# A change to a kernel

A Trainium2 kernel in raw Bass. Each change is traced through the code before it is run; then its result is given, and at the end why.

## The inputs

The reference program's inputs, by name, type and shape:

~~~text
x: float32 [16, 512, 64, 64]
L0_conv_K_w: float32 [49, 512]
L0_conv_K_b: float32 [49]
L0_conv_conv0_w: float32 [512, 512]
L0_conv_conv0_b: float32 [512]
L0_conv_ln_w: float32 [512, 7, 7]
L0_conv_ln_b: float32 [512, 7, 7]
L0_conv_conv1_w: float32 [512, 512]
L0_conv_conv1_b: float32 [512]
L1_conv_weights1: float32 [64, 64, 64, 64]
L1_conv_weights2: float32 [64, 64, 64, 64]
~~~

## The kernel

This version passes the check below. Parts that the changes do not touch are left out, as marked.

~~~python
import numpy as np
from contextlib import ExitStack
import concourse.bass as bass
from concourse import mybir
from concourse.alu_op_type import AluOpType as ALU
F32 = mybir.dt.float32
ACT = mybir.ActivationFunctionType
AX = mybir.AxisListType
P = 128
B, C, H, W = 16, 512, 64, 64
HW = H * W
K = 7
TAPS = K * K
PAD = K // 2
T = C // P
GN_EPS = 1e-5
LN_EPS = 1e-5
GN_CH = 16
EROWS = 8
KBLK = H // EROWS + 1
WP = W + 2 * PAD
ERUN = KBLK * WP
XCH = EROWS * ERUN
COPIES = 4
LOADED = 2
QCH = P // (COPIES * EROWS)
QUADS = P // (QCH * EROWS)
SLOTS = QCH * QUADS
G = C // SLOTS
JQ = 2
BAND = 3 * EROWS - 1
BROW = COPIES * BAND * JQ
WIN = 2 * EROWS * JQ
XR = 4
WR = 4
GH = G // 2
TK = 64
# ... lines 38 to 62 stand in the diff
        def sb(name, shape):
            return ctx.enter_context(nc.sbuf_tensor(name, shape, F32))
        def sem(name):
            return ctx.enter_context(nc.semaphore(name))
        xt = sb("xt", [P, T, HW])
        xp = sb("xp", [P, EROWS, KBLK, WP])
        z = sb("z", [P, HALF])
        e_t = sb("e_t", [P, 2, NB])
        x_t = sb("x_t", [P, 2, C])
        kw = sb("kw", [P, T, TK])
        kws = sb("kws", [P, T, TK])
        kb2 = sb("kb2", [P, 1])
        c0 = sb("c0", [P, T, C])
        c1 = sb("c1", [P, T, C])
        c0b = sb("c0b", [P, T])
        c1b = sb("c1b", [P, T])
        lnw = sb("lnw", [P, T, TAPS])
        lnb = sb("lnb", [P, T, TAPS])
        ident = sb("ident", [P, P])
        group_avg = sb("group_avg", [P, P])
        all_avg = sb("all_avg", [P, P])
        peer = sb("peer", [P, P])
# ... lines 85 to 87 left out
        step_mask = sb("step_mask", [P, G])
# ... lines 89 to 108 left out
        fmask = sb("fmask", [P, T, G])
        bandw = sb("bandw", [P, T, COPIES, BAND, JQ])
        cbias = sb("cbias", [P, G])
        xs = sb("xs", [P, XR, QUADS, ERUN])
        bands = sb("bands", [P, G * QUADS, WIN])
        ws = sb("ws", [P, WR, QUADS, 2, QCH, WIN // 2])
        ch_mask = sb("ch_mask", [P, QCH])
        stage = sb("stage", [P, 2, 2, NB])
        def bank(name):
            return ctx.enter_context(nc.psum_tensor(name, [P, NB], F32))
        conv_ps = [bank("conv_ps0"), bank("conv_ps1")]
        turn_ps = [bank("turn_ps0"), bank("turn_ps1")]
        eturn_ps = bank("eturn_ps")
        taps_ps = bank("taps_ps")
        small_ps = bank("small_ps")
        bias_ps = bank("bias_ps")
        mean_ps, var_ps = small_ps[:, 0:T], small_ps[:, T:2 * T]
        zb_ps, peer_ps, tot_ps = small_ps[:, 8:9], small_ps[:, 10:11], small_ps[:, 12:13]
        lnm_ps, lnv_ps = small_ps[:, 14:15], small_ps[:, 16:17]
        fil_ps = small_ps[:, 32:32 + T * TAPS].rearrange("p (t k) -> p t k", t=T)
        fil2_ps = small_ps[:, 256:256 + T * TAPS].rearrange("p (t k) -> p t k", t=T)
        consts_in = sem("consts_in")
        x_in_s = [sem(f"x_loaded{t}") for t in range(T)]
        x_padded = sem("x_padded")
        pads_set = sem("pads_set")
        xp_stored = sem("xp_stored")
        band_stored = sem("band_stored")
        bands_in = [sem("bands_in0"), sem("bands_in1")]
        expanded = sem("expanded")
        xs_in = [sem(f"xs_in{i}") for i in range(XR)]
        xs_clear = sem("xs_clear")
        shifted = sem("shifted")
        step_done = sem("step_done")
        evacuated = sem("evacuated")
        stored = [sem("stored0"), sem("stored1")]
        passed = sem("passed")
        pool_passed = sem("pool_passed")
        sp_passed = sem("sp_passed")
        dve_step = sem("dve_step")
        act_root = sem("act_root")
        act_exp = sem("act_exp")
        act_eturn = sem("act_eturn")
        s_stat = sem("s_stat")
        s_dev = sem("s_dev")
        s_var = sem("s_var")
        s_kws = sem("s_kws")
        s_z = sem("s_z")
        s_zmax = sem("s_zmax")
        s_nzmax = sem("s_nzmax")
        s_rsum = sem("s_rsum")
        s_xt = sem("s_xt")
        s_tapsn = sem("s_tapsn")
        s_fil = sem("s_fil")
        s_fmv = sem("s_fmv")
        s_lndev = sem("s_lndev")
        s_lnvar = sem("s_lnvar")
        s_relu = sem("s_relu")
        s_fmask = sem("s_fmask")
        s_band = sem("s_band")
        cbias_set = sem("cbias_set")
# ... lines 169 to 174 stand in the diff
            if batches > peeled:
                with eng.Fori(0, batches - peeled) as b:
                    body(b)
            for b in range(max(batches - peeled, 0), batches):
                body(b)
        def plan(b):
            if b is None:
                return False, 0
            if isinstance(b, int) and b == batches - 1:
                return True, None
            return True, b + 1
        @block.sync
        def _(sp):
            for dst, src in ((kw, kw_t), (kb2, k_b), (c0, c0_t), (c1, c1_t), (c0b, c0_b), (c1b, c1_b),
                             (lnw, ln_w), (lnb, ln_b), (ident, consts["ident"]), (group_avg, consts["group_avg"]),
                             (all_avg, consts["all_avg"]), (peer, consts["peer"]), (both, consts["both"]),
                             (fold, consts["fold"]), (slot_sel, consts["slot_sel"]), (step_mask, consts["step_mask"]),
                             (ch_mask, consts["ch_mask"])):
                sp.dma_start(dst[:], src).then_inc(consts_in, 16)
            sp.wait_ge(xs_clear, 1)
            def load_bands(b, h):
                if not (isinstance(b, int) and b == 0):
                    sp.wait_ge(expanded, b * (2 * G) - 2 * G + 2 * GH * (h + 1) + 2)
                    sp.sem_inc(sp_passed, 1)
                sp.wait_ge(band_stored, b * (16 * T) + 16 * T)
                sp.sem_inc(sp_passed, 1)
                for j in range(COPIES):
                    for ch in range(QCH):
                        off = (GH * h * SLOTS + ch) * BROW + j * BAND * JQ
                        row = band[b, off:off + WIN]
                        src = bass.AP(row.tensor, row.offset, [[JQ, EROWS], [QCH * BROW, GH * QUADS], [1, WIN]])
                        p0 = (j * QCH + ch) * EROWS
                        sp.dma_start(bands[p0:p0 + EROWS, GH * QUADS * h:GH * QUADS * (h + 1), :], src
                                     ).then_inc(bands_in[h], 16)
            def load_step(b, g):
                sp.wait_ge(step_done, b * G + g + 1)
                img = xpad[b, g * SLOTS * XCH:(g + 1) * SLOTS * XCH].rearrange("(q p w) -> p q w", q=QUADS, w=ERUN)
# ... lines 212 to 218 stand in the diff
                        load_bands(b, 1)
                    if g == BANDS_IN and not last:
                        load_bands(b + 1, 0)
            load_bands(0, 0)
            with sp.Fori(0, batches - 1) as b:
                batch(b, False)
            batch(batches - 1, True)
        @block.gpsimd
# ... lines 227 to 235 stand in the diff
                pool.wait_ge(step_done, b * G + g + 1 + XR - WR)
                for s in range(2):
                    lo = (1 - s) * EROWS * JQ
                    win = bands[:, QUADS * g:QUADS * (g + 1), lo:lo + WIN // 2]
# ... lines 240 to 263 stand in the diff
                        dst = band[b].rearrange("(g s w) -> s g w", g=G, s=SLOTS)[4 * t:4 * t + 4]
                        pool.dma_start(dst, bandw[:, t].rearrange("p j u q -> p (j u q)")).then_inc(band_stored, 16)
# ... lines 266 to 281 stand in the diff
            act.wait_ge(consts_in, NCONST)
# ... lines 283 to 295 stand in the diff
                if g == 0:
                    act.wait_ge(pe_step["cbias"], b + 1)
                    nc.scalar.copy(cbias[:], bias_ps[:, 0:G]).then_inc(cbias_set, 1)
                    act.wait_ge(cbias_set, b + 1)
                if g % 2 == 0:
                    act.wait_ge(stored[s], b * (16 * EROWS * G // 4) + 16 * EROWS * (g // 4) + 16)
                nc.scalar.activation(stage[:, s, g % 2, :], conv_ps[g % 2][:], ACT.Identity,
                                     bias=cbias[:, g:g + 1]).then_inc(evacuated, 1)
                if g % 2:
                    act.wait_ge(evacuated, b * G + g + 1 + 2)
                    img = y_out[b].rearrange("(s g) (k e) w -> e s g k w", g=G, e=EROWS)
                    for e in range(EROWS):
                        act.dma_start(img[e, :, g - 1:g + 1], stage[e::EROWS, s].rearrange("p g (k w) -> p g k w", w=W)
                                      ).then_inc(stored[s], 16)
            def prep_at(b, g):
                if g in XP_AT:
                    pad_copy(b, XP_AT[g])
                if g == ROOT_AT:
                    act.wait_ge(s_var, b + 1)
                    nc.scalar.activation(root[:], var[:], ACT.Sqrt).then_inc(act_root, 1)
                if g == EXP_AT:
                    act.wait_ge(s_nzmax, b + 1)
                    nc.scalar.activation(z[:], z[:], ACT.Exp, bias=nzmax[:, 0:1], accum_out=esum[:, 0:1]).then_inc(act_exp, 1)
                if g in ETURN_AT:
                    r = ETURN_AT.index(g)
                    act.wait_ge(pe_step["eturn"], 4 * b + r + 1)
                    if r >= 2:
                        act.wait_ge(pe_step["taps"], b * 16 + 4 * (r - 1))
                    nc.scalar.copy(e_t[:, r % 2, :], eturn_ps[:]).then_inc(act_eturn, 1)
# ... lines 325 to 327 left out
            def body(b):
                conv, a = plan(b)
                for g in range(G):
                    if conv:
                        evacuate(b, g)
                    if a is not None:
                        prep_at(a, g)
            over_batches(act, body)
            for s in range(2):
                act.wait_ge(stored[s], batches * 16 * EROWS * G // 4 + 16)
        @block.vector
        def _(dve):
            dve.wait_ge(consts_in, NCONST)
            dve.wait_ge(xs_clear, 2)
            v = nc.vector
            n = [0]
            base = [0]
            def done(ins):
                ins.then_inc(dve_step, 1)
                n[0] += 1
            def settle():
                dve.wait_ge(dve_step, base[0] + n[0])
            def shift(b, g):
                half = LOADED * QCH * EROWS
                dve.wait_ge(xs_in[g % XR], b * (16 * LOADED * G // XR) + 16 * LOADED * (g // XR + 1))
                v.tensor_copy(xs[half:2 * half, g % XR, :, 0:ERUN - LOADED], xs[0:half, g % XR, :, LOADED:ERUN]
                              ).then_inc(shifted, 1)
# ... lines 355 to 361 stand in the diff
                dve.sem_inc(passed, 1)
                for t in range(T):
                    done(v.bn_aggr(mv[:, t, :], stats[:, t].rearrange("p i s -> p (i s)")))
                settle()
# ... lines 366 to 372 stand in the diff
                settle()
                done(v.tensor_tensor(dev[:], dev[:], dev[:], ALU.mult))
                settle()
                v.tensor_tensor(dev[:], dev[:], mv[:, :, 1], ALU.add).then_inc(s_dev, 1)
            def group_var(b):
                dve.wait_ge(pe_step["var"], b + 1)
                v.tensor_scalar(var[:], var_ps, GN_EPS, None, ALU.add).then_inc(s_var, 1)
            def group_rstd(b):
                dve.wait_ge(act_root, 2 * b + 1)
                done(v.reciprocal(rstd[:], root[:]))
                settle()
                done(v.tensor_tensor(newt[:], rstd[:], rstd[:], ALU.mult))
                dve.wait_ge(s_var, b + 1)
                settle()
                done(v.tensor_tensor(newt[:], newt[:], var[:], ALU.mult))
                settle()
                done(v.tensor_scalar(newt[:], newt[:], -0.5, 1.5, ALU.mult, ALU.add))
                settle()
                done(v.tensor_tensor(rstd[:], rstd[:], newt[:], ALU.mult))
                settle()
                for t in range(T):
                    done(v.tensor_scalar(kws[:, t, :], kw[:, t, :], rstd[:, t:t + 1], None, ALU.mult))
                settle()
                dve.sem_inc(s_kws, 1)
            def logit_bias(b):
                dve.wait_ge(pe_step["zbias"], b + 1)
                done(v.tensor_tensor(zbias[:], kb2[:], zb_ps, ALU.subtract))
                settle()
            def logits(b, i):
                dve.wait_ge(pe_step["logits"], 4 * b + i + 1)
                v.tensor_scalar(z[:, i * NB:(i + 1) * NB], turn_ps[i % 2][:], zbias[:, 0:1], None, ALU.add).then_inc(s_z, 1)
            def logit_max(b):
                dve.wait_ge(s_z, 4 * b + 4)
                v.tensor_reduce(zmax[:], z[:], AX.X, ALU.max).then_inc(s_zmax, 1)
            def peer_max(b):
                dve.wait_ge(pe_step["peer"], b + 1)
# ... lines 409 to 411 left out
            def total(b):
                dve.wait_ge(pe_step["total"], b + 1)
                v.reciprocal(rsum[:], tot_ps).then_inc(s_rsum, 1)
            def turned(b, k):
                for i in (2 * k, 2 * k + 1):
                    dve.wait_ge(pe_step["xturn"], 32 * b + i + 1)
                    if k:
                        dve.wait_ge(pe_step["taps"], 16 * b + k)
                    v.tensor_copy(x_t[:, i % 2, :], turn_ps[i % 2][:]).then_inc(s_xt, 1)
            def normalise(b):
                dve.wait_ge(pe_step["taps"], 16 * b + 16)
                dve.wait_ge(s_rsum, b + 1)
                v.tensor_scalar(taps_n[:], taps_ps[:], rsum[:, 0:1], None, ALU.mult).then_inc(s_tapsn, 1)
            def taps(b):
                dve.wait_ge(pe_step["fold"], b + 1)
# ... lines 427 to 430 left out
                dve.sem_inc(s_fil, 1)
            def conv0(b):
                dve.wait_ge(pe_step["conv0"], b + 1)
# ... lines 434 to 437 left out
                dve.sem_inc(passed, 1)
                v.bn_aggr(fmv[:], fstat[:]).then_inc(s_fmv, 1)
            def ln_mean(b):
                dve.wait_ge(pe_step["lnm"], b + 1)
# ... lines 442 to 448 left out
            def ln_var(b):
                dve.wait_ge(pe_step["lnv"], b + 1)
# ... lines 451 to 471 left out
            def conv1(b):
                dve.wait_ge(pe_step["conv1"], b + 1)
# ... lines 474 to 482 left out
                rows = fil[:].rearrange("p t (i j) -> p t i j", j=K)
                for j in range(K):
                    done(v.tensor_copy(bandw[:, :, j % COPIES, EROWS + 1:EROWS + 1 + K, j // COPIES], rows[:, :, :, j]))
                settle()
                dve.sem_inc(s_band, 1)
# ... lines 488 to 494 left out
                dve.sem_inc(s_fmask, 1)
            pieces = {f.__name__: f for f in (group_mean, group_var, group_rstd, logit_bias, logit_max, peer_max, total,
# ... lines 497 to 499 left out
            for i in range(16):
                pieces[f"turned{i}"] = lambda b, i=i: turned(b, i)
            chunks = T * HW // NB
            per_step = chunks // (G - STATS_AT)
            def body(b):
                conv, a = plan(b)
                if a is None:
                    more = False
                else:
                    more = not (isinstance(a, int) and a == batches - 1)
                    n[0], base[0] = 0, a * DVE_STEPS + chunks + T
                for g in range(G):
                    if conv and g + AHEAD < G:
                        shift(b, g + AHEAD)
                    elif a is not None and g + AHEAD >= G:
                        shift(a, g + AHEAD - G)
                    if a is not None:
                        for name in DVE_AT.get(g, ()):
                            pieces[name](a)
                    if more and g >= STATS_AT:
                        for i in range(per_step):
                            stats_of(a + 1, per_step * (g - STATS_AT) + i)
                        if g == G - 1:
                            stats_end(a + 1)
                if more:
                    assert n[0] == DVE_STEPS, n
            for i in range(chunks):
                stats_of(0, i)
            stats_end(0)
            over_batches(dve, body, peeled=2)
        @block.tensor
        def _(pe):
# ... lines 532 to 552 stand in the diff
            def var_(b):
                pe.wait_ge(s_dev, b + 1)
                mm(var_ps, group_avg[:], dev[:], start=True, stop=True).then_inc(pe_step["var"], 1)
            def logit_bias(b):
                pe.wait_ge(s_kws, b + 1)
                for h in range(2):
                    for t in range(T):
                        ins = mm(zb_ps[TK * h:TK * h + TK], kws[:, t, :], mean[:, t:t + 1], start=t == 0, stop=t == T - 1)
                ins.then_inc(pe_step["zbias"], 1)
            def logits(b, i):
                if i >= 2:
                    pe.wait_ge(s_z, 4 * b + i - 1)
                else:
                    pe.wait_ge(s_xt, 32 * b)
                for t in range(T):
                    for h in range(2):
                        ins = mm(turn_ps[i % 2][TK * h:TK * h + TK, :], kws[:, t, :],
                                 xt[:, t, HALF * h + NB * i:HALF * h + NB * (i + 1)], start=t == 0, stop=t == T - 1)
                ins.then_inc(pe_step["logits"], 1)
            def peer_max(b):
                pe.wait_ge(s_zmax, b + 1)
                mm(peer_ps, peer[:], zmax[:], start=True, stop=True).then_inc(pe_step["peer"], 1)
            def total(b):
                pe.wait_ge(act_exp, b + 1)
                mm(tot_ps, both[:], esum[:], start=True, stop=True).then_inc(pe_step["total"], 1)
            def gather(b, i):
                if i < 16 and i % 4 == 0:
                    if i:
                        pe.wait_ge(act_eturn, 4 * b + i // 4)
                    for k in range(4):
                        ins = nc.tensor.transpose(eturn_ps[:, k * P:(k + 1) * P], z[:, (i + k) * P:(i + k + 1) * P], ident[:])
                    ins.then_inc(pe_step["eturn"], 1)
                if i < 16:
                    for h in range(2):
                        if i:
                            pe.wait_ge(s_xt, 32 * b + 2 * (i - 1) + h + 1)
                        elif h == 0:
                            pe.wait_ge(s_z, 4 * b + 4)
                        for t in range(T):
                            ins = nc.tensor.transpose(turn_ps[h][:, t * P:(t + 1) * P],
                                                      xt[:, t, HALF * h + P * i:HALF * h + P * (i + 1)], ident[:])
                        ins.then_inc(pe_step["xturn"], 1)
                if i:
# ... lines 596 to 600 left out
                    for h in range(2):
                        pe.wait_ge(s_xt, 32 * b + 2 * k + h + 1)
                        lhs = e_t[:, (k // 4) % 2, (k % 4) * P + TK * h:(k % 4) * P + TK * h + TK]
                        ins = mm(taps_ps[TK * h:TK * h + TK, :], lhs, x_t[:, h, :], start=k == 0, stop=k == 15)
                    ins.then_inc(pe_step["taps"], 1)
            def taps(b):
                pe.wait_ge(s_tapsn, b + 1)
                for t in range(T):
                    ins = mm(fil_ps[:, t, :], taps_n[:, t * P:(t + 1) * P], fold[:], start=t == 0, stop=t == T - 1,
                             skip_group_check=True)
                ins.then_inc(pe_step["fold"], 1)
            def dense(b, weights, src, dst, ready, signal):
                pe.wait_ge(ready, b + 1)
                for o in range(T):
                    for t in range(T):
                        ins = mm(dst[:, o, :], weights[:, t, o * P:(o + 1) * P], src[:, t, :], start=t == 0, stop=t == T - 1)
                ins.then_inc(signal, 1)
            def ln_mean(b):
                pe.wait_ge(s_fmv, b + 1)
                mm(lnm_ps, all_avg[:], fmv[:, 0:1], start=True, stop=True).then_inc(pe_step["lnm"], 1)
            def ln_var(b):
                pe.wait_ge(s_lndev, b + 1)
                mm(lnv_ps, all_avg[:], ln_s[:, 1:2], start=True, stop=True).then_inc(pe_step["lnv"], 1)
            def bias_fold(b):
                pe.wait_ge(s_fmask, b + 1)
                if not (isinstance(b, int) and b == 0):
                    pe.wait_ge(cbias_set, b)
                for t in range(T):
                    ins = mm(bias_ps[:, 0:G], slot_sel[:, t, :], fmask[:, t, :], start=t == 0, stop=t == T - 1)
                ins.then_inc(pe_step["cbias"], 1)
            steps = {"mean": mean_, "var": var_, "logit_bias": logit_bias, "peer_max": peer_max, "total": total,
                     "taps": taps, "ln_mean": ln_mean, "ln_var": ln_var, "bias_fold": bias_fold,
                     "conv0": lambda b: dense(b, c0, fil, fil2_ps, s_fil, pe_step["conv0"]),
                     "conv1": lambda b: dense(b, c1, fil0, fil_ps, s_relu, pe_step["conv1"])}
            for i in range(4):
                steps[f"logits{i}"] = lambda b, i=i: logits(b, i)
            for i in range(17):
                steps[f"gather{i}"] = lambda b, i=i: gather(b, i)
# ... lines 639 to 649 stand in the diff
    i = np.arange(P)
    f = np.float32
    group_avg = (i[:, None] // GN_CH == i[None] // GN_CH).astype(f) / f(GN_CH)
    peer = (i[:, None] == (i[None] + TK) % P).astype(f)
    fold = np.zeros((P, TAPS), f)
    for h in range(2):
        fold[TK * h + np.arange(TAPS), np.arange(TAPS)] = 1
    slot_sel = np.zeros((P, T, P), f)
    for t in range(T):
        slot_sel[:, t, :] = (4 * t + i[:, None] // G == i[None] // EROWS)
    step_mask = (i[:, None] % G == np.arange(G)[None]).astype(f)
    ident = np.eye(P, dtype=f)
    ch_mask = (i[:, None] // EROWS % QCH == np.arange(QCH)[None]).astype(f)
    return {"ch_mask": ch_mask, "ident": ident, "group_avg": group_avg, "all_avg": np.full((P, P), 1 / P, f), "peer": peer,
            "both": ident + peer, "fold": fold, "slot_sel": slot_sel, "step_mask": step_mask}
def layer0_layouts(K_w, K_b, c0_w, c0_b, ln_w, ln_b, c1_w, c1_b):
    def taps(a):
        return a.reshape(*a.shape[:-1], K, K)[..., ::-1, :].reshape(a.shape)
    def rows(a):
        return np.ascontiguousarray(a.reshape(T, P, -1).transpose(1, 0, 2))
    kw_t = np.zeros((C, TK), np.float32)
    kw_t[:, :TAPS] = taps(K_w.T)
    k_b = np.zeros((2, TK), np.float32)
    k_b[:, :TAPS] = taps(K_b)
    return {"kw_t": rows(kw_t), "k_b": k_b.reshape(P, 1), "c0_t": rows(c0_w.T), "c1_t": rows(c1_w.T),
            "c0_b": rows(c0_b)[:, :, 0], "c1_b": rows(c1_b)[:, :, 0],
            "ln_w": rows(taps(ln_w.reshape(C, TAPS))), "ln_b": rows(taps(ln_b.reshape(C, TAPS)))}
FCH = 64
HALFK = H // 2 + 1
SGRP = FCH // GN_CH
RI = 2
SPEC = W * RI
KQ = 16
def forward(nc, y_out, spec, consts, batches):
    with ExitStack() as ctx:
        def sb(name, shape):
            return ctx.enter_context(nc.sbuf_tensor(name, shape, F32))
        def sem(name):
            return ctx.enter_context(nc.semaphore(name))
        img = sb("img", [P, 2, FCH, W])
# ... lines 690 to 702 left out
        h_ps = [ctx.enter_context(nc.psum_tensor(f"h_ps{i}", [P, NB], F32)) for i in range(2)]
        w_ps = [ctx.enter_context(nc.psum_tensor(f"w_ps{i}", [P, NB], F32)) for i in range(2)]
# ... lines 705 to 719 left out
        NW = HALFK // 3
        STEPS = 20
        block = ctx.enter_context(nc.Block())
        def pairs(eng, body):
            with eng.Fori(0, batches // 2) as i:
# ... lines 725 to 727 left out
        def _(sp):
            for dst, src in ((half_avg, consts["half_avg"]), (fh, consts["fh"]), (fw, consts["fw"])):
                sp.dma_start(dst[:], src).then_inc(consts_in, 16)
            def body(b, k, b0):
                sp.wait_ge(img_used, b + 1)
                for blk in range(2):
                    lo = blk * (C - FCH)
                    sp.dma_start(img[FCH * blk:FCH * (blk + 1), k], y_out[b, lo:lo + FCH].rearrange("c h w -> h c w")
# ... lines 736 to 738 left out
        def _(pool):
            def body(b, k, b0):
# ... lines 741 to 743 left out
                pool.sem_inc(spec_free, 1)
            pairs(pool, body)
        @block.vector
        def _(dve):
            v = nc.vector
            counts = []
            def body(b, k, b0):
                n = [0]
                def done(ins):
                    ins.then_inc(dve_step, 1)
# ... lines 754 to 758 left out
                size = GN_CH * W
# ... lines 760 to 763 left out
                dve.sem_inc(passed, 1)
# ... lines 765 to 767 left out
                dve.sem_inc(s_stat, 1)
# ... lines 769 to 792 left out
                for g in range(SGRP):
                    part = flat[:, size * g:size * (g + 1)]
                    v.tensor_scalar(part, part, mean[:, g:g + 1], rstd[:, g:g + 1], ALU.subtract, ALU.mult).then_inc(s_norm, 1)
# ... lines 796 to 802 left out
            dve.sem_inc(xh_done, 2)
            dve.sem_inc(s_norm, 1)
            dve.sem_inc(spec_free, 2)
# ... lines 806 to 808 left out
        def _(act):
            act.sem_inc(zh_done, 2)
            def body(b, k, b0):
                act.wait_ge(s_var, b + 1)
                nc.scalar.activation(root[:], var[:], ACT.Sqrt).then_inc(s_root, 1)
                for i in range(NH):
# ... lines 815 to 817 left out
                    src = h_ps[i % 2][:, 0:4 * 2 * HALFK].rearrange("p (c g k) -> p c g k", c=4, g=2)
                    nc.scalar.copy(zh[:, k, :, 4 * i:4 * i + 4, :].rearrange("p g c k -> p c g k"), src).then_inc(zh_done, 1)
            pairs(act, body)
        @block.tensor
        def _(pe):
            mm = nc.tensor.matmul
            pe.wait_ge(consts_in, 48)
            pe.sem_inc(img_used, 2)
            def body(b, k, b0):
                pe.wait_ge(s_stat, b + 1)
                mm(s_ps[:, 0:SGRP], half_avg[:], mv[:, :, 0], start=True, stop=True).then_inc(pe_mean, 1)
                pe.wait_ge(s_dev, b + 1)
                mm(s_ps[:, SGRP:2 * SGRP], half_avg[:], dev[:], start=True, stop=True).then_inc(pe_var, 1)
                pe.wait_ge(s_norm, b * SGRP + SGRP + 1)
                for i in range(NH):
                    pe.wait_ge(zh_done, b * NH + i + 1)
                    for c in range(4):
                        for r in range(RI):
                            ins = mm(h_ps[i % 2][FCH * r:FCH * r + FCH, 2 * HALFK * c:2 * HALFK * (c + 1)],
                                     img[:, k, 4 * i + c, :], fh[:, r, :], start=True, stop=True)
                    ins.then_inc(h_done, 1)
                pe.wait_ge(h_done, b * NH + NH)
                pe.sem_inc(img_used, 1)
                pe.wait_ge(zh_done, b * NH + NH + 2)
                for i in range(NW):
                    pe.wait_ge(xh_done, b * NW + i + 1)
                    for j in range(3):
                        lhs = zh[:, k].rearrange("p g c k -> p (g c) k")[:, :, 3 * i + j]
                        ins = mm(w_ps[(k * NW + i) % 2][:, SPEC * j:SPEC * (j + 1)], lhs, fw[:], start=True, stop=True)
                    ins.then_inc(w_done, 1)
            pe.sem_inc(w_done, 1)
            pairs(pe, body)
def mix(nc, w1, w2, spec, mixed, cols, consts, batches):
    with ExitStack() as ctx:
        def sb(name, shape):
            return ctx.enter_context(nc.sbuf_tensor(name, shape, F32))
        def sem(name):
            return ctx.enter_context(nc.semaphore(name))
        rows_a = sb("rows_a", [P, 2, FCH, 2 * W])
        rows_b = sb("rows_b", [P, 2, FCH, 2 * W])
        even = sb("even", [P, 2, KQ, 2 * FCH])
        xk = sb("xk", [P, 2, batches, W, RI])
        xr = sb("xr", [P, 2, W, RI, batches])
        yk = sb("yk", [P, W // 4, P])
        yt = sb("yt", [P, batches * P])
        zt = sb("zt", [P, batches * P])
        gw = sb("gw", [P, P])
        m_ps = [ctx.enter_context(nc.psum_tensor(f"m_ps{i}", [P, NB], F32)) for i in range(2)]
# ... lines 866 to 871 left out
        turned = sem("m_turned")
# ... lines 873 to 882 left out
        NC = batches * P // NB
        RB = RI * batches
# ... lines 885 to 891 left out
        def _(sp):
            sp.dma_start(gw[:], consts["gw"]).then_inc(consts_in, 16)
            for blk, w in ((0, w1), (1, w2)):
                sp.dma_start(rows_a[FCH * blk:FCH * (blk + 1), 1, :, 0:W], w[:, :, 0, :]).then_inc(w0_in, 16)
            def load_rows(kx, ring):
                for blk, w in ((0, w1), (1, w2)):
                    part = slice(FCH * blk, FCH * (blk + 1))
                    sp.dma_start(rows_a[part, ring].rearrange("p o (r w) -> p o r w", r=2), w[:, :, bass.ds(kx, 2), :]
                                 ).then_inc(w_in[ring], 16)
                    sp.dma_start(rows_b[part, ring].rearrange("p o (r w) -> p o r w", r=2), w[:, :, bass.ds(H - 1 - kx, 2), :]
# ... lines 902 to 909 left out
            with sp.Fori(0, HALFK // 4 - 1) as i:
                for j in range(4):
# ... lines 912 to 915 left out
                    sp.wait_ge(turned, kx)
                    load_spec(kx + 1, j % 2)
                    sp.wait_ge(y_out, kx * 128)
                    sp.sem_inc(passed, 1)
                    sp.wait_ge(c_done, kx * NC)
                    load_mixed(kx - 1)
            for kx in range(HALFK - 4, HALFK + 1):
# ... lines 923 to 925 left out
                if kx + 1 < HALFK:
                    sp.wait_ge(turned, kx)
                    load_spec(kx + 1, (kx + 1) % 2)
                sp.wait_ge(y_out, kx * 128)
                sp.sem_inc(passed, 1)
# ... lines 931 to 933 left out
        def _(dve):
# ... lines 935 to 937 left out
            def body(kx, par, ring, first):
                a_row, b_row = (0, 1) if first else (1, 0)
                a, bb = rows_a[:, ring], rows_b[:, ring]
                if isinstance(kx, int):
                    dve.wait_ge(w0_in, 32)
                    bb, b_row = a, 0
                elif first:
                    dve.wait_ge(w_in[ring], 16 * (kx - 1 - 2 * ring) + 64)
                a = a[:, :, W * a_row:W * (a_row + 1)]
                bb = bb[:, :, W * b_row:W * (b_row + 1)]
                for i in range(W // KQ):
                    dve.wait_ge(mixed_done, 4 * kx + i + 3)
                    for blk in range(2):
                        part = slice(FCH * blk, FCH * (blk + 1))
                        out = even[part, i % 2, :, FCH * blk:FCH * (blk + 1)].rearrange("p k o -> p o k")
                        top = W - KQ * i
                        if i == 0:
                            v.tensor_tensor(out[:, :, 0:1], a[part, :, 0:1], bb[part, :, 0:1], ALU.add).then_inc(even_parts, 1)
                            v.tensor_tensor(out[:, :, 1:KQ], a[part, :, 1:KQ], bb[part, :, W - KQ + 1:W][:, :, ::-1], ALU.add
                                            ).then_inc(even_parts, 1)
                        else:
                            v.tensor_tensor(out, a[part, :, KQ * i:KQ * (i + 1)], bb[part, :, top - KQ + 1:top + 1][:, :, ::-1],
                                            ALU.add).then_inc(even_parts, 1)
                    dve.wait_ge(even_parts, 10 * kx + 2 * i + 4)
                    dve.sem_inc(even_done, 1)
            frequencies(dve, body)
        @block.scalar
        def _(act):
            act.sem_inc(y_copied, 2)
            act.sem_inc(c_copied, 2)
            def turn(kx, par):
                act.wait_ge(xk_in[par], (kx - par) * 8 + 16)
                act.wait_ge(mixed_done, 4 * kx)
                nc.scalar.copy(xr[:, par], xk[:, par].rearrange("p b k r -> p k r b")).then_inc(turned, 1)
            def mix_out(kx):
                for i in range(4):
# ... lines 974 to 976 left out
                    nc.scalar.copy(yk[:, 4 * i:4 * i + 4].rearrange("p s c -> p (s c)"), m_ps[i % 2][:]
                                   ).then_inc(y_copied, 1)
                act.wait_ge(y_copied, 4 * kx + 4 + 2)
                dst = mixed[kx].rearrange("(s q r) b c -> q r b s c", q=4, r=RI)
                for q in range(4):
                    for r in range(RI):
                        p0 = q * 32 + r * batches
                        act.dma_start(dst[q, r], yk[p0:p0 + batches]).then_inc(y_out, 16)
            def inverse_out(kx):
                for i in range(NC):
# ... lines 987 to 989 left out
                    nc.scalar.copy(zt[:, NB * i:NB * (i + 1)], c_ps[i % 2][:]).then_inc(c_copied, 1)
                act.wait_ge(c_copied, kx * NC + NC + 2)
                dst = cols.rearrange("w r b c -> w r (b c)")
                act.dma_start(dst[:, kx, :], zt[0:W]).then_inc(z_out, 16)
                im = H + (kx > 0) if isinstance(kx, int) and kx in (0, HALFK - 1) else H // 2 + kx
                act.dma_start(dst[:, im, :], zt[W:2 * W]).then_inc(z_out, 16)
# ... lines 996 to 1012 left out
        def _(pe):
            mm = nc.tensor.matmul
            pe.wait_ge(consts_in, 16)
            pe.wait_ge(cleared, 1)
            pe.sem_inc(mixed_done, 4)
            pe.sem_inc(c_done, NC)
            def products(kx, par):
                pe.wait_ge(turned, kx + 1)
                for i in range(4):
                    pe.wait_ge(even_done, 4 * kx + i + 1)
                    pe.wait_ge(y_copied, 4 * kx + i + 1)
                    for s in range(4):
                        for q in range(4):
                            kw = 16 * i + 4 * s + q
                            lhs = xr[:, par, kw].rearrange("p r b -> p (r b)")
                            ins = mm(m_ps[i % 2][32 * q:32 * q + RB, P * s:P * (s + 1)], lhs, even[:, i % 2, kw % KQ, :],
                                     start=True, stop=True)
                    ins.then_inc(mixed_done, 1)
            def inverse(kx):
                pe.wait_ge(yt_in, 16 * kx + 16)
                for i in range(NC):
                    pe.wait_ge(c_copied, kx * NC + i + 1)
                    mm(c_ps[i % 2][:], gw[:], yt[:, NB * i:NB * (i + 1)], start=True, stop=True).then_inc(c_done, 1)
# ... lines 1036 to 1041 left out
def backward(nc, y_out, cols, consts, batches):
    with ExitStack() as ctx:
        def sb(name, shape):
            return ctx.enter_context(nc.sbuf_tensor(name, shape, F32))
        def sem(name):
            return ctx.enter_context(nc.semaphore(name))
        zb = sb("zb", [P, 2, W // 2, P])
        xb = sb("xb", [P, 2, HW])
        gh = sb("gh", [P, P])
        ps = [ctx.enter_context(nc.psum_tensor(f"d_ps{i}", [P, NB], F32)) for i in range(4)]
# ... lines 1052 to 1057 left out
        ND = W // 2 // 4
        block = ctx.enter_context(nc.Block())
        def pairs(eng, body):
            with eng.Fori(0, batches // 2) as i:
# ... lines 1062 to 1064 left out
        def _(sp):
            sp.dma_start(gh[:], consts["gh"]).then_inc(consts_in, 16)
            for k in range(2):
                sp.sem_inc(outs[k], 16)
            def body(b, k, b0):
                src = cols[:, 0:H, b, :].rearrange("(u v) r c -> v r u c", v=2)
                for v in range(2):
                    if v == 0:
                        sp.wait_ge(added, b * ND - ND + 4 + 2 * ND)
                    sp.dma_start(zb[H * v:H * (v + 1), k], src[v]).then_inc(zb_in[k], 16)
                sp.wait_ge(outs[k], b0 * 16 + 16)
                for blk in range(2):
                    lo = blk * (C - FCH)
                    sp.dma_start(xb[FCH * blk:FCH * (blk + 1), k], y_out[b, lo:lo + FCH].rearrange("c h w -> c (h w)")
# ... lines 1079 to 1081 left out
        def _(pe):
            pe.wait_ge(consts_in, 16)
            def body(b, k, b0):
                pe.wait_ge(zb_in[k], b0 * 16 + 32)
                for i in range(ND):
                    pe.wait_ge(added, b * ND + i + 1 + 2 * ND)
                    for j in range(4):
                        ins = nc.tensor.matmul(ps[i % 4][:, P * j:P * (j + 1)], zb[:, k, 4 * i + j, :], gh[:], start=True, stop=True)
                    ins.then_inc(d_done, 1)
            pairs(pe, body)
        @block.vector
        def _(dve):
            dve.sem_inc(added, 4 + 2 * ND)
            def body(b, k, b0):
                dve.wait_ge(xb_in[k], b0 * 16 + 32)
                img = xb[:, k].rearrange("p (h w) -> p w h", w=W)
# ... lines 1098 to 1103 left out
        def _(act):
            def body(b, k, b0):
                act.wait_ge(added, b * ND + ND + 4 + 2 * ND)
                for blk in range(2):
                    lo = blk * (C - FCH)
                    act.dma_start(y_out[b, lo:lo + FCH].rearrange("c h w -> c (h w)"), xb[FCH * blk:FCH * (blk + 1), k]
                                  ).then_inc(outs[k], 16)
            pairs(act, body)
            for k in range(2):
                act.wait_ge(outs[k], 16 * batches + 16)
def layer1_constants():
# ... lines 1115 to 1123 left out
    fw = np.zeros((RI, W, W, RI))
    fw[0, :, :, 0], fw[1, :, :, 0], fw[0, :, :, 1], fw[1, :, :, 1] = cos, sin, -sin, cos
    gw = np.zeros((W, RI, RI, W))
    gw[:, 0, 0], gw[:, 1, 0], gw[:, 0, 1], gw[:, 1, 1] = cos, -sin, sin, cos
    rows = np.zeros((H, H))
    rows[:HALFK] = 2 * cos[:HALFK]
    rows[0] /= 2
    rows[HALFK - 1] /= 2
    rows[HALFK:] = -2 * sin[1:HALFK - 1]
    rows /= 2 * HW
    gh = np.zeros((2, H, 2, H))
    gh[0, :, 0], gh[1, :, 1] = rows, rows
    half = np.zeros((P, P))
    half[:FCH, :FCH] = half[FCH:, FCH:] = 1 / FCH
    return {"half_avg": half.astype(f), "fh": fh.reshape(P, RI, 2 * HALFK).astype(f), "fw": fw.reshape(P, SPEC).astype(f),
            "gw": gw.reshape(P, P).astype(f), "gh": gh.reshape(P, P).astype(f)}
def build(nc, ap, out, consts):
    def scratch(name, shape):
        return nc.dram_tensor(name, shape, F32).ap()
    layer0(nc, ap["x"], out, scratch("xpad", [B, G * SLOTS * XCH]), scratch("band", [B, G * SLOTS * BROW]),
# ... lines 1144 to 1146 left out
    cols = scratch("cols", [W, H + 2, B, P])
# ... lines 1148 to 1150 left out
_OUT = ((B, C, H, W), "float32")
# ... lines 1152 to 1168 left out
~~~

## The check

Each version is built for the chip and then run in the instruction-level simulator with its race detector on. The run must end, and the outputs must be finite and agree with the reference within bounds. A version can fail by a data race, a semaphore race, a deadlock, NaN or inf, wrong values, a read of memory that it has not written, or a refusal by the build. The simulator fills memory that was never written with NaN and refuses most reads of bytes that still belong to an earlier tile. The race detector takes semaphore waits and drains, with what follows from them, as order. Queue order serves between TensorE's matmuls and transposes, except in the row-tile case below; on another engine it does not order a compute instruction's write after an earlier compute instruction's read, whatever the distance. It also counts as data races, when nothing orders them, two engines on one PSUM bank and 32-partition quadrant, reads included; two matmuls from different row tiles of one tiling mode into one bank and quadrant; and two Pool instructions in which different Q7 cores both read or both write the same 16 partitions, the cores being counted from each operand's start partition. A wait on an engine's compute instruction covers its earlier compute instructions. Most reads of SBUF or PSUM bytes last written under another tensor's name are refused, padding included.

## Change 1, to the kernel above

~~~diff
--- before.py
+++ after.py
@@ -38,25 +38,26 @@
 HALF = HW // 2
 NB = 512
 PE_AT = {0: ["mean"], 1: ["var"], 3: ["logit_bias", "logits0"], 4: ["logits1", "logits2"],
-         5: ["logits3"], 7: ["peer_max"], 8: ["total"],
+         5: ["logits3"], 7: ["peer_max"], 9: ["total"],
          18: ["taps"], 19: ["conv0"], 20: ["ln_mean"], 21: ["ln_var"], 23: ["conv1"], 24: ["bias_fold"]}
 for _n in range(9):
-    PE_AT.setdefault(9 + _n, []).extend([f"gather{2 * _n}"] + ([f"gather{2 * _n + 1}"] if _n < 8 else []))
+    PE_AT.setdefault(9 + _n, [])[:0] = ([f"gather{2 * _n}"] + ([f"gather{2 * _n + 1}"] if _n < 8 else []))
 DVE_AT = {0: ["group_mean"], 1: ["group_var"], 2: ["group_rstd"], 3: ["logit_bias", "logits0"],
-          4: ["logits1", "logits2"], 5: ["logits3", "logit_max"], 7: ["peer_max"], 8: ["total"],
+          4: ["logits1", "logits2"], 5: ["logits3", "logit_max"], 7: ["peer_max"],
           17: ["normalise"], 18: ["taps"], 19: ["conv0"], 20: ["ln_mean"], 21: ["ln_var"], 22: ["ln_relu"],
           23: ["conv1"]}
 for _n in range(8):
-    DVE_AT[9 + _n] = [f"turned{2 * _n}", f"turned{2 * _n + 1}"]
+    DVE_AT[9 + _n] = ["total"] * (_n == 0) + [f"turned{2 * _n}", f"turned{2 * _n + 1}"]
 STATS_AT = 24
-XP_AT = {1: 0, 5: 1, 9: 2, 13: 3}
-EXP_AT = 7
+XP_AT = {1 + 2 * u: u for u in range(2 * T)}
+EXP_AT = 8
 ROOT_AT, LN_ROOT_AT = 1, 21
-BORDER_AT = {3: 0, 6: 1, 10: 2, 14: 3}
-IMAGE_AT = 17
+BORDER_AT = {4 + 2 * u: u for u in range(2 * T)}
+IMAGE_AT = 18
 BAND_AT = 25
 BANDS_IN = 28
 AHEAD = 2
+EXPAND_AHEAD = 3
 ETURN_AT = [9, 11, 13, 15]
 def layer0(nc, x_in, y_out, xpad, band, kw_t, k_b, c0_t, c0_b, c1_t, c1_b, ln_w, ln_b, consts, batches):
     with ExitStack() as ctx:
@@ -169,6 +170,7 @@
         pe_step = {n: sem("pe_" + n) for n in ("mean", "var", "zbias", "logits", "peer", "total", "eturn",
                                                 "xturn", "taps", "fold", "conv0", "lnm", "lnv", "conv1", "cbias")}
         NCONST = 16 * 17
+        RIMS = 7
         block = ctx.enter_context(nc.Block())
         def over_batches(eng, body, peeled=1):
             body(None)
@@ -212,7 +214,7 @@
                 for j in range(LOADED):
                     sp.dma_start(xs[32 * j:32 * j + 32, g % XR, :, 0:ERUN - j], img[:, :, j:ERUN]).then_inc(xs_in[g % XR], 16)
             def batch(b, last):
-                sp.wait_ge(xp_stored, b * (16 * T) + 16 * T)
+                sp.wait_ge(xp_stored, b * (32 * T) + 32 * T)
                 for g in range(G):
                     load_step(b, g)
                     if g == XR - 1:
@@ -227,9 +229,10 @@
         def _(pool):
             nc.gpsimd.memset(xs[:], 0.0).then_inc(xs_clear, 1)
             nc.gpsimd.memset(bandw[:], 0.0).then_inc(xs_clear, 1)
-            def load_image(b):
-                for t in range(T):
-                    pool.dma_start(xt[:, t, :], x_in[b, t * P:(t + 1) * P].rearrange("c h w -> c (h w)")).then_inc(x_in_s[t], 16)
+            def load_image(b, u):
+                t, part = u // 2, slice(HALF * (u % 2), HALF * (u % 2) + HALF)
+                pool.dma_start(xt[:, t, part], x_in[b, t * P:(t + 1) * P].rearrange("c h w -> c (h w)")[:, part]
+                               ).then_inc(x_in_s[t], 16)
             def expand(b, g):
                 if g % GH == 0:
                     pool.wait_ge(bands_in[g // GH], b * (16 * COPIES * QCH) + 16 * COPIES * QCH)
@@ -240,24 +243,32 @@
                     nc.gpsimd.tensor_tensor(ws[:, g % WR, :, s], win.unsqueeze(2).broadcast_to([P, QUADS, QCH, WIN // 2]),
                                             ch_mask[:].unsqueeze(1).unsqueeze(3).broadcast_to([P, QUADS, QCH, WIN // 2]),
                                             ALU.mult).then_inc(expanded, 1)
-            def border(b, t):
+            def border(b, u):
+                t, half = divmod(u, 2)
                 pool.wait_ge(s_kws, b + 1)
-                pool.wait_ge(xp_stored, b * (16 * T) + 16 * t)
-                pool.sem_inc(pool_passed, 1)
-                for rim in (xp[:, :, :, 0:PAD], xp[:, :, :, WP - PAD:WP],
-                            xp[:, EROWS - PAD:EROWS, 0, PAD:WP - PAD], xp[:, 0:EROWS - PAD, KBLK - 1, PAD:WP - PAD]):
+                if u >= 2:
+                    pool.wait_ge(xp_stored, b * (32 * T) + 16 * (u - 1))
+                    pool.sem_inc(pool_passed, 1)
+                lo = 4 * half
+                rims = [xp[:, lo:lo + 4, :, 0:PAD], xp[:, lo:lo + 4, :, WP - PAD:WP]]
+                if half == 0:
+                    rims += [xp[:, 0:4, KBLK - 1, PAD:WP - PAD]]
+                else:
+                    rims += [xp[:, EROWS - PAD:EROWS, 0, PAD:WP - PAD], xp[:, 4:EROWS - PAD, KBLK - 1, PAD:WP - PAD]]
+                for rim in rims:
                     nc.gpsimd.tensor_scalar(rim, rim, 0.0, mean[:, t:t + 1], ALU.mult, ALU.add).then_inc(pads_set, 1)
-                pool.wait_ge(x_padded, b * T + t + 1)
-                pool.wait_ge(pads_set, b * 4 * T + 4 * t + 4 + 1)
-                dst = xpad[b].rearrange("(g s w) -> s g w", g=G, s=SLOTS)[4 * t:4 * t + 4]
-                pool.dma_start(dst, xp[:].rearrange("p e k w -> p (e k w)")).then_inc(xp_stored, 16)
+                pool.wait_ge(x_padded, b * (2 * T) + u + 1)
+                pool.wait_ge(pads_set, b * (RIMS * T) + RIMS * t + (RIMS if half else 3) + 1)
+                dst = xpad[b].rearrange("(g s h w) -> h s g w", g=G, s=SLOTS, h=2)[half, 4 * t:4 * t + 4]
+                pool.dma_start(dst, xp[:, lo:lo + 4].rearrange("p e k w -> p (e k w)")).then_inc(xp_stored, 16)
             def prep_at(b, g):
                 if g in BORDER_AT:
                     border(b, BORDER_AT[g])
-                if g == IMAGE_AT and not (isinstance(b, int) and b == batches - 1):
-                    pool.wait_ge(pe_step["xturn"], 32 * b + 32)
-                    pool.wait_ge(x_padded, b * T + T)
-                    load_image(b + 1)
+                if IMAGE_AT <= g < IMAGE_AT + 2 * T and not (isinstance(b, int) and b == batches - 1):
+                    if g == IMAGE_AT:
+                        pool.wait_ge(pe_step["xturn"], 32 * b + 32)
+                        pool.wait_ge(x_padded, b * (2 * T) + 2 * T)
+                    load_image(b + 1, g - IMAGE_AT)
                 if g == BAND_AT:
                     pool.wait_ge(s_band, b + 1)
                     for t in range(T):
@@ -266,16 +277,17 @@
             def body(b):
                 conv, a = plan(b)
                 for g in range(G):
-                    if conv and g + AHEAD < G:
-                        expand(b, g + AHEAD)
-                    elif a is not None and g + AHEAD >= G:
-                        expand(a, g + AHEAD - G)
+                    if conv and g + EXPAND_AHEAD < G:
+                        expand(b, g + EXPAND_AHEAD)
+                    elif a is not None and g + EXPAND_AHEAD >= G:
+                        expand(a, g + EXPAND_AHEAD - G)
                     if a is not None:
                         prep_at(a, g)
             pool.sem_inc(expanded, 2)
             nc.gpsimd.memset(xp[:], 0.0).then_inc(pads_set, 1)
             pool.wait_ge(pads_set, 1)
-            load_image(0)
+            for u in range(2 * T):
+                load_image(0, u)
             over_batches(pool, body, peeled=2)
         @block.scalar
         def _(act):
@@ -283,13 +295,19 @@
             act.sem_inc(evacuated, 2)
             for s in range(2):
                 act.sem_inc(stored[s], 16)
-            def pad_copy(b, t):
-                act.wait_ge(x_in_s[t], b * 16 + 16)
-                act.wait_ge(xp_stored, b * (16 * T) + 16 * t)
+            def pad_copy(b, u):
+                t, half = divmod(u, 2)
+                act.wait_ge(x_in_s[t], b * 32 + 32)
+                if u >= 2:
+                    act.wait_ge(xp_stored, b * (32 * T) + 16 * (u - 1))
+                elif not (isinstance(b, int) and b == 0):
+                    act.wait_ge(xp_stored, b * (32 * T))
                 src = xt[:, t, :].rearrange("p (k h w) -> p h k w", h=EROWS, w=W)
-                low = EROWS - PAD
-                nc.scalar.copy(xp[:, 0:low, 0:KBLK - 1, PAD:PAD + W], src[:, 0:low][:, ::-1])
-                nc.scalar.copy(xp[:, low:EROWS, 1:KBLK, PAD:PAD + W], src[:, low:EROWS][:, ::-1]).then_inc(x_padded, 1)
+                for lo, hi, k in ((0, 4, 0),) if half == 0 else ((4, EROWS - PAD, 0), (EROWS - PAD, EROWS, 1)):
+                    rows = src[:, 0:EROWS - PAD] if k == 0 else src[:, EROWS - PAD:EROWS]
+                    rows = rows[:, ::-1][:, lo - (EROWS - PAD) * k:hi - (EROWS - PAD) * k]
+                    ins = nc.scalar.copy(xp[:, lo:hi, k:k + KBLK - 1, PAD:PAD + W], rows)
+                ins.then_inc(x_padded, 1)
             def evacuate(b, g):
                 s = (g // 2) % 2
                 act.wait_ge(step_done, b * G + g + 1 + XR)
@@ -355,7 +373,7 @@
             def stats_of(b, i):
                 t, k = divmod(i, HW // NB)
                 if k == 0:
-                    dve.wait_ge(x_in_s[t], b * 16 + 16)
+                    dve.wait_ge(x_in_s[t], b * 32 + 32)
                 done(v.bn_stats(stats[:, t, k, :], xt[:, t, k * NB:(k + 1) * NB]))
             def stats_end(b):
                 settle()
@@ -366,7 +384,7 @@
                 dve.sem_inc(s_stat, 1)
             def group_mean(b):
                 dve.wait_ge(pe_step["mean"], b + 1)
-                dve.wait_ge(pads_set, 4 * T * b + 1)
+                dve.wait_ge(pads_set, RIMS * T * b + 1)
                 done(v.tensor_copy(mean[:], mean_ps))
                 settle()
                 done(v.tensor_tensor(dev[:], mv[:, :, 0], mean[:], ALU.subtract))
@@ -532,21 +550,20 @@
             mm = nc.tensor.matmul
             pe.wait_ge(consts_in, NCONST)
             pe.sem_inc(step_done, XR)
-            def conv_step(b, g):
-                pe.wait_ge(shifted, b * G + g + 1)
-                pe.wait_ge(expanded, b * (2 * G) + 2 * g + 2 + 2)
-                pe.wait_ge(evacuated, b * G + g + 1)
+            def conv_step(b, g, s):
+                if s == 0:
+                    pe.wait_ge(shifted, b * G + g + 1)
+                    pe.wait_ge(expanded, b * (2 * G) + 2 * g + 2 + 2)
+                    pe.wait_ge(evacuated, b * G + g + 1)
                 out = conv_ps[g % 2]
-                n = 0
-                for s in range(2):
-                    for jq in range(JQ):
-                        for q in range(QUADS):
-                            lhs = ws[:, g % WR, q, s].rearrange("p c (e q) -> p (c e) q", q=JQ)[:, :, jq]
-                            rhs = xs[:, g % XR, q, :].rearrange("p (k w) -> p k w", w=WP)[
-                                :, s:s + KBLK - 1, COPIES * jq:COPIES * jq + W]
-                            ins = mm(out[32 * q:32 * q + 32, :], lhs, rhs, start=n < QUADS, stop=n >= 12)
-                            n += 1
-                ins.then_inc(step_done, 1)
+                for jq in range(JQ):
+                    for q in range(QUADS):
+                        lhs = ws[:, g % WR, q, s].rearrange("p c (e q) -> p (c e) q", q=JQ)[:, :, jq]
+                        rhs = xs[:, g % XR, q, :].rearrange("p (k w) -> p k w", w=WP)[
+                            :, s:s + KBLK - 1, COPIES * jq:COPIES * jq + W]
+                        ins = mm(out[32 * q:32 * q + 32, :], lhs, rhs, start=s == 0 and jq == 0, stop=s == 1 and jq == JQ - 1)
+                if s == 1:
+                    ins.then_inc(step_done, 1)
             def mean_(b):
                 pe.wait_ge(s_stat, b + 1)
                 mm(mean_ps, group_avg[:], mv[:, :, 0], start=True, stop=True).then_inc(pe_step["mean"], 1)
@@ -639,11 +656,15 @@
             def body(b):
                 conv, a = plan(b)
                 for g in range(G):
+                    work = PE_AT.get(g, ()) if a is not None else ()
                     if conv:
-                        conv_step(b, g)
-                    if a is not None:
-                        for name in PE_AT.get(g, ()):
-                            steps[name](a)
+                        conv_step(b, g, 0)
+                    for name in work[:-1]:
+                        steps[name](a)
+                    if conv:
+                        conv_step(b, g, 1)
+                    for name in work[-1:]:
+                        steps[name](a)
             over_batches(pe, body)
 DVE_STEPS = 84
 def layer0_constants():
~~~

### Trace

1. Diff, hunk by hunk.
 - Tables: PE `total` moves from step 8 to 9, and gathers are inserted with `[:0] =`. DVE `total` goes to the front of step 9. `EXP_AT` is 8. Pad copies and borders become eight halves. `EXPAND_AHEAD = 3`.
 - `RIMS = 7`, and the SP wait on `xp_stored` becomes 32*T per batch.
 - `load_image` becomes two half DMAs per `t` on `x_in_s[t]`.
 - `border` works on half `xp` tiles, with `xp_stored`, `pads_set`, `x_padded` and DRAM `xpad`.
 - Pool `prep_at` and `body`: image loads at steps 18 to 25, and expand runs three steps ahead into `ws`.
 - ACT `pad_copy` is split by half.
 - DVE: counts for `x_in_s` and `pads_set`.
 - PE: `conv_step` is split into two halves around the prep work, with all but the last prep item between them.

2. Tables in numbers. Initially `9: ["total"]`. For `_n = 0`, `PE_AT.setdefault(9, [])[:0] = ["gather0", "gather1"]` inserts at the front, giving `["gather0", "gather1", "total"]`. Steps 10 to 16 hold two gathers each and step 17 holds `gather16`. `DVE_AT[9]` is `["total", "turned0", "turned1"]`.

3. Do PE and DVE agree at step 9? Take batch 0, `body(None)`, where `a = 0` and there is no conv.
 - PE issues `work[:-1]`, which is `gather0` and then `gather1`, and after that `total`.
 - `gather(0, 0)`: four transposes of `z` into `eturn_ps`, `pe_step["eturn"]` = 1. Then `pe.wait_ge(s_z, 4)`, xt transposes into `turn_ps[0]` and `turn_ps[1]`, `pe_step["xturn"]` = 2.
 - `gather(0, 1)`: i = 1, so with h = 0 it meets `pe.wait_ge(s_xt, 32 * b + 2 * (i - 1) + h + 1)`, that is `s_xt >= 1`.
 - The printed increment of `s_xt` is in `turned`, first made by `turned0`.
 - DVE runs `total(0)` before `turned0`: `dve.wait_ge(pe_step["total"], b + 1)`, that is 1.
 - `pe_step["total"]` is incremented only by PE `total`, queued behind `gather1`.
 The cycle is PE `gather1` -> DVE `turned0` -> DVE `total` -> PE `total` -> PE `gather1`. Each engine issues in order and the waits block, so no schedule avoids it. Neither involves a left-out line: the part of `gather` that is missing comes after the blocking wait.

4. Does `gather0` still have order after the exponential? ACT does `act.wait_ge(s_nzmax, b + 1)` and rewrites `z` at step 8. The printed PE wait on `act_exp` is inside `total`, which formerly ran at step 8 ahead of `gather0`. Now the transposes read `z[:, 0:512]` with no wait of their own. The preceding `peer_max` waits only on `s_zmax`, which precedes the exponential. In a later batch conv step 9 waits for `evacuated` through step 7, while the exponential follows ACT's evacuation of step 8. So the read of `z` and ACT's write are unordered: a data race as well.

5. `xp_stored`. `border(0)` and `border(1)` each issue a store of 16, without waiting for each other. `border(2)` and `pad_copy(2)` wait for 16 while both may be in flight. The Trainium skill's DMA page says completions of two DMAs sharing a semaphore can fill each other's count and that one queue does not order them. Does a later wait separate them? `border(1)` waits for `x_padded` 2 and `pads_set` 8, and `pad_copy(1)` in batch 0 has no `xp_stored` wait. So store 1 can meet the wait meant for store 0. This is a possible semaphore race; at u = 3 the target 32 with three stores issued has the same form.

6. Batch wrap of `xp`: `border(b, 0)` writes rims with no `xp_stored` wait. On Pool, `expand(b-1, 7)` precedes it and waits for `step_done` = (b-1)*32 + 8, so with the initial 4 conv step 3 is done. That step needs `shifted`, `xs_in` and an SP load behind `xp_stored >= 128*b`. Ordered. ACT's first halves wait for `xp_stored` 128*b directly.

7. Counts. Rims: half 0 has 3, half 1 has 4, total 7. Target for t = 0, half 0: 0 + 3 + 1 = 4, with the memset's 1. Half 1: 8. For t = 3, half 1: 21 + 7 + 1 = 29 = 28 + 1. These close. `x_in_s[t]` waits for 32*b + 32, the full total of both half DMAs, and the next image load is behind `xturn` and `x_padded` of the batch.

8. Geometry. Rows 0:4 come from reversed source rows 4..1, rows 4:5 from row 0, rows 5:8 from reversed source rows 7..5. For k = 1 the slice is `0:3`. The edges: KBLK-1 rows 0:4 and 4:5, block 0 rows 5:8. All bytes are covered. DRAM rows split by `h=2` take 4*ERUN elements each, matching `xp[:, lo:lo + 4]`.

9. Expand ahead 3 with WR = 4: `expand(g+3)` waits for conv step g-1, which released slot (g+3)%4. Bands: Pool step 29 needs `bands_in[0]`, loaded by SP at step 28 after `band_stored` from Pool step 25. No cycle there.

10. Conv halves: `start` is true for s = 0, jq = 0 in each quadrant and `stop` for the last. The work in between writes other banks (`turn_ps`, `eturn_ps`, `taps_ps`, `small_ps`), so the open group in `conv_ps` keeps its bits.

11. Ranking. The cycle at step 9 of the first prep pass is certain on every schedule and stops PE and DVE for good. The unordered `z` read and the shared `xp_stored` count lie in the same stretch and could be reported instead if the detector stops a run at once. The forecast is that the run does not end.

Verdict before the run: it deadlocks (chance of passing: 2 in 100).

### Result

The version failed with a semaphore race.

~~~text
SemaphoreRace: Activation (I-1613) waits for semaphore $107 xp_stored >= 16, which can be met by Pool (I-840) (incremented it to 16) and also by Pool (I-848) (incremented it to 32): on hardware the wait may pass after either.
~~~

## Trying a fix

Step 5 found this: the wait of 16 is the ACT one in `pad_copy(2)`, I-840 and I-848 are the stores of `border(0)` and `border(1)`, both in flight on `xp_stored`. Each `xp` half needs its own count. Steps 3 and 4 also hold, so PE `total` must precede `gather0`.

~~~diff
--- before.py
+++ after.py
@@ -42,5 +42,5 @@
          18: ["taps"], 19: ["conv0"], 20: ["ln_mean"], 21: ["ln_var"], 23: ["conv1"], 24: ["bias_fold"]}
 for _n in range(9):
-    PE_AT.setdefault(9 + _n, [])[:0] = ([f"gather{2 * _n}"] + ([f"gather{2 * _n + 1}"] if _n < 8 else []))
+    PE_AT.setdefault(9 + _n, []).extend([f"gather{2 * _n}"] + ([f"gather{2 * _n + 1}"] if _n < 8 else []))
 DVE_AT = {0: ["group_mean"], 1: ["group_var"], 2: ["group_rstd"], 3: ["logit_bias", "logits0"],
           4: ["logits1", "logits2"], 5: ["logits3", "logit_max"], 7: ["peer_max"],
@@ -133,5 +133,5 @@
         x_padded = sem("x_padded")
         pads_set = sem("pads_set")
-        xp_stored = sem("xp_stored")
+        xp_stored = [sem("xp_stored0"), sem("xp_stored1")]
         band_stored = sem("band_stored")
         bands_in = [sem("bands_in0"), sem("bands_in1")]
@@ -215,5 +215,6 @@
                     sp.dma_start(xs[32 * j:32 * j + 32, g % XR, :, 0:ERUN - j], img[:, :, j:ERUN]).then_inc(xs_in[g % XR], 16)
             def batch(b, last):
-                sp.wait_ge(xp_stored, b * (32 * T) + 32 * T)
+                for half in range(2):
+                    sp.wait_ge(xp_stored[half], b * (16 * T) + 16 * T)
                 for g in range(G):
                     load_step(b, g)
@@ -248,5 +249,5 @@
                 pool.wait_ge(s_kws, b + 1)
                 if u >= 2:
-                    pool.wait_ge(xp_stored, b * (32 * T) + 16 * (u - 1))
+                    pool.wait_ge(xp_stored[half], b * (16 * T) + 16 * t)
                     pool.sem_inc(pool_passed, 1)
                 lo = 4 * half
@@ -261,5 +262,5 @@
                 pool.wait_ge(pads_set, b * (RIMS * T) + RIMS * t + (RIMS if half else 3) + 1)
                 dst = xpad[b].rearrange("(g s h w) -> h s g w", g=G, s=SLOTS, h=2)[half, 4 * t:4 * t + 4]
-                pool.dma_start(dst, xp[:, lo:lo + 4].rearrange("p e k w -> p (e k w)")).then_inc(xp_stored, 16)
+                pool.dma_start(dst, xp[:, lo:lo + 4].rearrange("p e k w -> p (e k w)")).then_inc(xp_stored[half], 16)
             def prep_at(b, g):
                 if g in BORDER_AT:
@@ -299,8 +300,5 @@
                 t, half = divmod(u, 2)
                 act.wait_ge(x_in_s[t], b * 32 + 32)
-                if u >= 2:
-                    act.wait_ge(xp_stored, b * (32 * T) + 16 * (u - 1))
-                elif not (isinstance(b, int) and b == 0):
-                    act.wait_ge(xp_stored, b * (32 * T))
+                act.wait_ge(xp_stored[half], b * (16 * T) + 16 * t)
                 src = xt[:, t, :].rearrange("p (k h w) -> p h k w", h=EROWS, w=W)
                 for lo, hi, k in ((0, 4, 0),) if half == 0 else ((4, EROWS - PAD, 0), (EROWS - PAD, EROWS, 1)):
~~~

Each half now has one store in flight: the next store on its semaphore follows the waits of Pool and of ACT, through `x_padded`. Four stores per half give 16*T, which SP awaits twice. With `total` first, the gathers follow `act_exp`, and `gather1` stays behind the second conv half, so ACT can evacuate step 9. The remaining risk is a left-out use of `xp_stored` or an order at the batch wrap of `xp` that the detector does not see. Chance of passing: 84 in 100.

The patched version passed the check.

The run confirms that the version ends with right values and no reported race; on a chip it was not run. The patch cures the fault: one store per `xp` half is in flight, and both halves may still overlap. It gives up the insertion of the gathers ahead of PE `total`; that hunk was not tested alone. The forecast's tie between `gather1` and ACT's evacuation of step 9 likely rests on a left-out line of `gather`.

## Why change 1 failed

The message names the fault: the wait counts only the increment of the first store, and that of the second is ordered neither after the wait nor after the first store's increment. Either order would make it safe. The earlier kernel made every border wait for `16 * t` before it issued another store, so one was in flight.

A chip would be harmed too. The Trainium skill's DMA page says that the 16 engines finish independently and that two DMAs sharing a semaphore can fill each other's count. ACT could then overwrite `xp` rows 0:4 while the first store still reads them (not run).

The trace in hindsight. Step 11 went wrong. Step 5 had the exact fault with the right numbers but called it "possible", and step 11 put the step 9 cycle above it as "certain on every schedule". It left open whether the detector stops a run at once, and it placed the shared count "in the same stretch" as the cycle, although it comes earlier.

The tables gave the order. `XP_AT` puts `pad_copy(0, 2)` at ACT step 5, and `BORDER_AT` puts the two stores at Pool steps 4 and 6. None of these waits on anything from PE step 9, and a deadlock shows only once every engine has stopped.

The cycle of step 3 and the unordered read of step 4 still hold by the code; no run showed either. The patched version has neither. With `.extend`, PE `total` stands first in step 9, so its `act_exp` wait precedes `gather0`, and DVE `total` no longer depends on a PE item behind `gather1`.

To carry over. When a DMA is split in two on one semaphore, look at each wait for an intermediate count: it is a semaphore race if the increment that it does not count is ordered neither after that wait nor after the increments that it counts. A wait for the full count of both, as on `x_in_s[t]`, needs no order between the two. Such a race can be reported before a deadlock placed later in the queues.
